# A change to a kernel

A Trainium2 kernel in raw Bass. Each change is traced through the code before it is run; then its result is given, and at the end why.

## The inputs

From the reference program:

~~~python
kernel_name = 'mk_xattn_ffn_d1_seqx_r4_08d96b'
~~~

The reference program's inputs, by name, type and shape:

~~~text
x: float32 [16, 256, 256]
ctx_1024: float32 [16, 256, 256]
L0_xattn_w_q: float32 [256, 256]
L0_xattn_w_k: float32 [256, 256]
L0_xattn_w_v: float32 [256, 256]
L0_xattn_w_o: float32 [256, 256]
L0_ffn_q_node_w: float32 [15, 256]
L0_ffn_q_node_b: float32 [15]
L0_ffn_q_w1: float32 [16, 256, 64]
L0_ffn_q_b1: float32 [16, 64]
L0_ffn_q_w2: float32 [16, 64, 256]
L0_ffn_q_b2: float32 [16, 256]
L0_ffn_k_node_w: float32 [15, 256]
L0_ffn_k_node_b: float32 [15]
L0_ffn_k_w1: float32 [16, 256, 64]
L0_ffn_k_b1: float32 [16, 64]
L0_ffn_k_w2: float32 [16, 64, 256]
L0_ffn_k_b2: float32 [16, 256]
L0_ffn_v_node_w: float32 [15, 256]
L0_ffn_v_node_b: float32 [15]
L0_ffn_v_w1: float32 [16, 256, 64]
L0_ffn_v_b1: float32 [16, 64]
L0_ffn_v_w2: float32 [16, 64, 256]
L0_ffn_v_b2: float32 [16, 256]
~~~

## The kernel

This version passes the check below. Parts that the changes do not touch are left out, as marked.

~~~python
from contextlib import ExitStack
import concourse.bass as bass
import numpy as np
from concourse import mybir
FP, BF, FR, I32 = mybir.dt.float32, mybir.dt.bfloat16, mybir.dt.float32r, mybir.dt.int32
ALU, ACT, AX = mybir.AluOpType, mybir.ActivationFunctionType, mybir.AxisListType
P = 128
NB, S, D = 16, 256, 256
T = S // P
C = D // P
NH = 16
DK = D // NH
# ... lines 13 to 16 left out
TREES, LEAVES, NODES, HID = 3, 16, 15, 64
TL = TREES * LEAVES
RUN = P
NTOK = NB * S
BLOCKS = (NTOK - LEAVES) // RUN + LEAVES
BLOCKS += -BLOCKS % 8
ROWS = BLOCKS * RUN
EPS = 1e-5
NEG = -3.0e38
SC = DK ** -0.5
SC2 = D ** -0.5
# ... lines 28 to 33 stand in the diff
W2, B1 = C * HID, C * HID + D
WROW = B1 + 1
HORDER = [8 * c + 2 * g + par for c in range(C) for par in range(HQ) for g in range(4)]
def build(nc, x, ctxT, wqT, wkT, wvT, woT, nodeT, nodeb, leafw1, leafw2, out):
    ctx = ExitStack()
    scope = ExitStack()
    with ctx:
        def sb(name, shape, dt=FP, at=ctx):
            return at.enter_context(nc.sbuf_tensor(name, shape, dt))
        def sem(name):
            return ctx.enter_context(nc.semaphore(name))
        def sems(name, n=2):
            return [sem(f"{name}{i}") for i in range(n)]
        xs_dram = [nc.dram_tensor(f"xs_dram{t}", [ROWS, D], FP, kind="Internal").ap() for t in range(TREES)]
        parts_dram = [nc.dram_tensor(f"parts_dram{i}", [2, C, 2, P, S], FP, kind="Internal").ap() for i in range(2)]
        ys_dram = [nc.dram_tensor(f"ys_dram{t}", [ROWS, D], FP, kind="Internal").ap() for t in range(TREES)]
        x1_dram = nc.dram_tensor("x1_dram", [NTOK, D], FP, kind="Internal").ap()
        ident = sb("ident", [P, P])
        identb = sb("identb", [P, P], BF)
# ... lines 53 to 66 stand in the diff
        def at(name, shape, dt=FP):
            return sb(name, shape, dt, scope)
# ... lines 69 to 75 stand in the diff
        xn = [at(f"xn{i}", [P, T, D]) for i in range(2)]
        xnT = at("xnT", [P, C * S])
        q_hi, q_lo, k_hi, k_lo = ([at(f"{n}{i}", [P, C, S], FR) for i in range(2)]
# ... lines 79 to 81 left out
        vp = [at(f"vp{i}", [P, T, NH, 32]) for i in range(2)]
        pt = at("pt", [P, NH, 384])
        mneg = [at(f"mneg{i}", [P, T, NH]) for i in range(2)]
        m_hi, m_lo = at("m_hi", [NH, S], FR), at("m_lo", [NH, S], FR)
        nd = [at(f"nd{i}", [P, C * S]) for i in range(HQ)]
        rden = [at(f"rden{i}", [P, T * C * 4]) for i in range(HQ)]
# ... lines 88 to 94 stand in the diff
        ve1, ve2, rs1, rs2 = (at(n, [P, T]) for n in ("ve1", "ve2", "rs1", "rs2"))
        mhalf = at("mhalf", [P, T])
        sc = at("sc", [P, T, TREES * NODES])
# ... lines 98 to 124 stand in the diff
        prT = [sb(f"prT{i}", [P, T, S]) for i in range(2)]
        m2, mb2, sum2, rsum2 = ([sb(f"{n}{i}", [P, T]) for i in range(2)]
                                for n in ("m2", "mb2", "sum2", "rsum2"))
        x1r = [sb(f"x1r{i}", [P, T, D]) for i in range(U)]
        res = [sb(f"res{i}", [P, T, D]) for i in range(U)]
# ... lines 130 to 152 stand in the diff
        q_in, k_in = sem("q_in"), sem("k_in")
        qk_in, v_in = sems("qk_in", U), sems("v_in", U)
        (idx_cp, tq_ps, qT_sb, tk_ps, kT_sb, s2_ps, m2_sb, mb2_sb, e2_sb, rs2_sb, pT_ps, pT_sb, o_ps,
         res_sb) = (sem(n) for n in ("idx_cp tq_ps qT_sb tk_ps kT_sb s2_ps m2_sb mb2_sb e2_sb rs2_sb "
                                     "pT_ps pT_sb o_ps res_sb").split())
        x1r_in, r_out = sems("x1r_in", U), sems("r_out", U)
        def ge(eng, semaphore, value):
            if not isinstance(value, int) or value > 0:
# ... lines 161 to 182 stand in the diff
        def _(sp):
            def load_x(b, s):
                ge(sp, xn_done, T * (b - 1))
                sp.dma_start(xt[s][:], x[bass.ds(b * S, S), :].rearrange("(t p) d -> p t d", p=P)).then_inc(x_in[s], 16)
            def load_c(b, s):
                ge(sp, v_ps, b - 1)
                sp.dma_start(ct[s][:], ctxT[bass.ds(b * D, D), :].rearrange("(c p) k -> p c k", p=P)).then_inc(c_in[s], 16)
# ... lines 190 to 192 left out
            def unload(b, n, s, m):
# ... lines 194 to 199 left out
                for r, part in enumerate((hi, lo)):
                    sp.dma_start(parts_dram[s][m, :, r].rearrange("c p k -> p c k"), part[s][:].bitcast(FP)).then_inc(unloaded[s], 16)
            def stack(b, s, r, ms=(0, 1)):
# ... lines 203 to 206 left out
                    return parts_dram[s][m, c, r0:r1].rearrange("r (d h e) k -> (r d) h e k", h=4, e=HQ)[:, :, par, :]
                for m, full, at_row, src in ((0, q4, 0, rows(0, 0, 2)), (0, q4, 2, rows(0, 1, 2)), (0, q4, 3, rows(0, 0, 1)),
# ... lines 209 to 216 stand in the diff
                    stack(b + 1, 1 - u, 2)
                if has(b, 1):
# ... lines 219 to 229 stand in the diff
                    ge(sp, x1_sb, b - 1)
                    sp.dma_start(x1_dram[bass.ds((b - 2) * S, S), :].rearrange("(t p) d -> p t d", p=P),
                                 x1[u][:]).then_inc(x1_out[u], 16)
                if has(b, 2):
                    sp.wait_ge(unloaded[u], 64 * (n + 1) + 32)
                    unload(b + 2, n + 1, u, 1)
                    stack(b + 2, u, 0, ms=(0,))
                    sp.wait_ge(unloaded[u], 64 * (n + 2))
                    stack(b + 2, u, 0, ms=(1,))
                if has(b, 3) and not early:
                    load_c(b + 3, 1 - u)
                if has(b, 2):
                    stack(b + 2, u, 1)
# ... lines 243 to 259 stand in the diff
                g = i * UP + w
                ge(sp, xbT_ps, g + 1 - UP)
                sp.dma_start(xb[w][:], pair_rows(xs_dram[tree], g - tree * PAIRB)).then_inc(xb_in[w], 16)
            def store_pair(tree, i, w):
                g = i * UP + w
                sp.wait_ge(y_sb, g + 1)
# ... lines 266 to 280 stand in the diff
                return ap[bass.ds(b * S, S), :].rearrange("(t p) d -> p t d", p=P)
            def load_qk(i, u):
# ... lines 283 to 285 left out
                for dst, src in ((qr, q_all), (kr, k_all)):
                    sp.dma_start(dst[u][:].rearrange("p t d -> p (t d)"),
                                 src[:, bass.ds(b, 1), :].rearrange("p o n -> p (o n)")).then_inc(qk_in[u], 16)
# ... lines 289 to 306 left out
                    load_x1r(i, u)
            for u in range(U):
# ... lines 309 to 315 stand in the diff
            def project(ps, w, actT):
# ... lines 317 to 321 left out
            def scores(b, n, u, j):
# ... lines 323 to 329 left out
                for e in range(2):
                    last = mm(S_BANKS[:, e, P:S + P], identb[:], mask2[:], start=False, stop=True)
                last.then_inc(s_ps, 1)
# ... lines 333 to 339 stand in the diff
                    t, ps, q, k = 2 * p + e, ST_BANKS[:, e, :], q4[u], k4[u]
                    mm(ps[:, 0:S], k[0:KM, t, 0:P], q[0:KM, t, :], start=True, stop=True)
                    last = mm(ps[:, S:S + P], k[0:KM, t, P:S], q[0:KM, t, P:S], start=True, stop=True)
# ... lines 343 to 365 left out
            def step(b, n, u):
                for j in range(PAIRS):
# ... lines 368 to 390 left out
                    if j == 2 and has(b, -3):
# ... lines 392 to 398 left out
                        mm(G6[:, 256:256 + TL], onesb[:], o[:, TL:2 * TL], start=False, stop=True
                           ).then_inc(rank_ps, 1)
                    if j == 3 and has(b, 2):
# ... lines 402 to 404 left out
                        project(G7, wk, lambda c: ct[u][:, c, :]).then_inc(k_ps, 1)
                    if j == 3 and has(b, -1):
# ... lines 407 to 419 stand in the diff
                        pe.wait_ge(kh_sb, upto(b, 2))
                        pe.wait_ge(kl_sb, upto(b, 2))
# ... lines 422 to 452 left out
                    if j == 7 and has(b, 3):
# ... lines 454 to 457 left out
                        for t in range(T):
                            for c in range(C):
                                last = nc.tensor.transpose(G6[:, c * S + t * P:c * S + t * P + P],
                                                           xn[1 - u][:, t, c * P:c * P + P], ident[:])
# ... lines 462 to 468 stand in the diff
                pe.wait_ge(xb_in[u], 16 * (i + 1))
# ... lines 470 to 564 left out
        def _(act):
# ... lines 566 to 575 left out
            def step(b, n, u):
                for j in range(PAIRS):
                    if j == 0 and has(b, 2):
                        act.wait_ge(xnT_ps, b + 3)
                        ge(act, q_ps, b + 2)
                        nc.scalar.copy(xnT[:], G6[:]).then_inc(xnT_sb, 1)
                    if j == 2 and has(b, 2):
                        act.wait_ge(q_ps, b + 3)
                        ge(act, unloaded[u], 64 * (n + 1))
                        nc.scalar.copy(q_hi[u][:].rearrange("p c k -> p (c k)"), G7[:]).then_inc(qh_sb, 1)
                    if j == 3 and has(b, -1):
                        weighed(b, 0)
                    if j == 7 and has(b, -1):
                        act.wait_ge(aT_ps, b)
                        ge(act, wo_ps, b - 1)
                        nc.scalar.copy(aT[:], W_BANKS[1][:]).then_inc(aT_sb, 1)
# ... lines 592 to 601 stand in the diff
                        act.wait_ge(xn2T_ps, b - 1)
                        ge(act, node_ps, b - 2)
                        nc.scalar.copy(xn2T[:], G6[:]).then_inc(xn2T_sb, 1)
                    if j == 6 and has(b, 1):
                        act.wait_ge(v_ps, b + 2)
                        ge(act, pv_ps, 4 * b)
                        nc.scalar.copy(vp[1 - u][:].rearrange("p t h c -> p (t h) c")[:, :, 0:DK],
                                       G7[:].rearrange("p (m c) -> p m c", c=DK)).then_inc(v_sb, 1)
                    if j >= LAG and has(b, 0):
                        exps(b, j - LAG)
                    if j < LAG and has(b, -1):
                        exps(b - 1, j + PAIRS - LAG)
                    if j == 1 and has(b, 0):
                        act.wait_ge(mh_sb, b + 1)
                        act.wait_ge(ml_sb, b + 1)
                        ge(act, st_ps, PAIRS * (b - 1))
                        act.dma_start(q4[u][KS:KS + 1, :, :].bitcast(FP), m_hi[:].bitcast(FP)).then_inc(m_row, 16)
                        act.dma_start(q4[u][KS + 1:KS + 2, :, :].bitcast(FP), m_lo[:].bitcast(FP)).then_inc(m_row, 16)
            for dst, src in ((wq, wqT), (wk, wkT), (wv, wvT), (wo, woT)):
                act.dma_start(dst[:], src.rearrange("(c p) n -> p c n", p=P)).then_inc(weights, 16)
# ... lines 622 to 628 stand in the diff
                act.wait_ge(xbT_ps, g + 1)
                ge(act, h_ps, g - 1)
                nc.scalar.copy(xbT[u % 2][:].rearrange("p c e k -> p (c e k)"), banks[u % 2][:]).then_inc(xbT_sb, 1)
# ... lines 632 to 684 left out
        def _(v):
# ... lines 686 to 731 left out
            def step(b, n, u):
                for j in range(PAIRS):
# ... lines 734 to 739 left out
                    if has(b, 1):
# ... lines 741 to 743 left out
                        for t, cols in ((1, slice(0, S)), (0, slice(S, S + P))):
                            last = nc.vector.tensor_reduce(mneg[1 - u][:, t, 2 * j:2 * j + 2], S_BANKS[:, :, cols],
                                                           axis=AX.X, op=ALU.max, negate=True)
# ... lines 747 to 749 left out
                    if j == 0 and has(b, 0):
                        v.wait_ge(mT_ps, b + 1)
                        ge(v, m_row, 32 * b)
                        nc.vector.tensor_copy(m_hi[:], G6[0:NH, 0:S]).then_inc(mh_sb, 1)
                        v.wait_ge(mh_sb, b + 1)
                        nc.vector.tensor_tensor(m_lo[:], G6[0:NH, 0:S], m_hi[:].bitcast(FP), ALU.subtract).then_inc(ml_sb, 1)
                    if j == 2 and has(b, 2):
                        low_part(b, u, q_hi, q_lo, qh_sb, ql_sb)
# ... lines 758 to 769 stand in the diff
                        low_part(b, u, k_hi, k_lo, kh_sb, kl_sb)
                    if j == 4 and has(b, -1):
# ... lines 772 to 778 stand in the diff
                nc.vector.tensor_tensor(sc[:], G6[:, 0:128].rearrange("p (t m) -> p t m", t=T)[:, :, 0:TREES * NODES],
                                        ndb[:], ALU.add).then_inc(sc_sb, 1)
                v.wait_ge(sc_sb, b - 1)
                scr = sc[:].rearrange("p t (r m) -> p (t r) m", m=NODES)
                nc.vector.tensor_scalar(g2[:, :, :, 1], scr, 0.0, None, ALU.is_ge).then_inc(g_step, 1)
                nc.vector.tensor_scalar(g2[:, :, :, 0], scr, 0.0, None, ALU.is_lt).then_inc(g_step, 1)
                v.wait_ge(g_step, 2 * (b - 1))
                R = T * TREES
                src = g2[:, :, 0, :]
                for lvl, (dst, done) in enumerate(((l2[:], lvl2), (l3[:], lvl3),
# ... lines 789 to 857 stand in the diff
            v.wait_ge(hT_pad, 4)
            for u in range(2):
# ... lines 860 to 881 stand in the diff
                ge(v, s2_ps, b - 1)
# ... lines 883 to 921 left out
            finals(NB // U - 1, False)
        @block.gpsimd
# ... lines 924 to 933 stand in the diff
            pool.affine_select(out=m2v, in_=m2v, compare_op=ALU.is_ge, fill=NEG, base=0,
# ... lines 935 to 943 stand in the diff
                apart(gp)
                pool.tensor_scalar(ve[:], mv[:, :, 1], EPS, None, ALU.add).then_inc(var_sem, 1)
                gp.wait_ge(var_sem, b + 1)
                pool.tensor_tensor(rs[:], ve[:], mhalf[:], ALU.pow).then_inc(rstd_sem, 1)
            def select(b, p):
                gp.wait_ge(exp_sb, PAIRS * b + p + 1)
                apart(gp)
                for cols in (slice(0, P), slice(S, S + P)):
                    dg = pt[:, 2 * p:2 * p + 2, cols]
# ... lines 953 to 960 stand in the diff
                        rsqrt(b + 3, aggr1, mv1, ve1, var1, rs1, rstd1, (xn_done, T * (b + 3)))
                    if j >= LAG and has(b, 0):
# ... lines 963 to 992 stand in the diff
                    gp.indirect_dma_start(rows_all[:, t // T, (t % T) * D:(t % T) * D + D], None, ys_dram[tree],
                                          bass.IndirectOffsetOnAxis(ap=place[:, m:m + 1], axis=0)).then_inc(done, 16)
            for s in range(UP):
                gp.wait_ge(y_out[s], 16 * TREES * PAIRB // UP)
            def gather(i, u):
# ... lines 998 to 1000 left out
                pool.tensor_copy(pidx[u][:], place[:, bass.ds(b * T * TREES, T * TREES)]).then_inc(idx_cp, 1)
# ... lines 1002 to 1013 left out
def kernel(**a):
# ... lines 1015 to 1019 left out
    leafw1 = f["w1"].reshape(TREES, LEAVES, C, P, HID).transpose(0, 3, 1, 2, 4).reshape(TREES, P, LEAVES, C * HID)
    leafw2 = np.zeros((TREES, HID + 1, LEAVES, D + 1), np.float32)
# ... lines 1022 to 1042 left out
~~~

## The check

Each version is built for the chip and then run in the instruction-level simulator with its race detector on. The run must end, and the outputs must be finite and agree with the reference within bounds. A version can fail by a data race, a semaphore race, a deadlock, NaN or inf, wrong values, a read of memory that it has not written, or a refusal by the build. The simulator fills memory that was never written with NaN and refuses most reads of bytes that still belong to an earlier tile.

## Change 1, to the kernel above

~~~diff
--- before.py
+++ after.py
@@ -28,6 +28,9 @@
 PAIRS = NH // 2
 STACKS = 5
 LAG = 3
+RING = 3
+NAL = 22
+PIECES = 4
 U = 4
 UP = 4
 PAIRB = BLOCKS // 2
@@ -53,14 +56,24 @@
         mask2 = sb("mask2", [P, 2 * P], BF)
         trib = sb("trib", [P, P], BF)
         onesb = sb("onesb", [P, P], BF)
-        xn2 = sb("xn2", [P, NB, T * D])
-        onehot = sb("onehot", [P, NB, T * TL], BF)
-        rank = sb("rank", [P, NB, T * TREES])
-        count = sb("count", [P, TL])
-        PAD = LEAVES // 2
-        run = [sb(f"run{i}", [P, TREES, PAD + LEAVES]) for i in range(5)]
-        count_i = [sb(f"count_i{i}", [P, TREES, LEAVES], I32) for i in range(3)]
+        xn2s = [sb(f"xn2s{i}", [P, T, D]) for i in range(RING)]
+        zero = sb("zero", [P, D])
+        wl0 = sb("wl0", [P, LEAVES, WROW])
         place = sb("place", [P, NB * T * TREES], I32)
+        cnt = [sb(f"cnt{i}", [P, TL]) for i in range(2)]
+        cnt_i = sb("cnt_i", [P, TL], I32)
+        pages = [sb(f"pages{i}", [P, TL], I32) for i in range(2)]
+        ends = [sb(f"ends{i}", [P, TL]) for i in range(2)]
+        shift = [sb(f"shift{i}", [P, TL]) for i in range(2)]
+        smask, lidx, npg, npsum, first, moved, delta, dstep, inside0, inside1, owner, owned = (
+            sb(n, [P, TL]) for n in ("smask", "lidx", "npg", "npsum", "first", "moved", "delta", "dstep",
+                                     "inside0", "inside1", "owner", "owned"))
+        pgno_i, lidx_i = sb("pgno_i", [P, 1], I32), sb("lidx_i", [P, TL], I32)
+        pgno = sb("pgno", [P, 1])
+        rk, over, jump, base, row, own = (sb(n, [P, T, TL]) for n in ("rk", "over", "jump", "base", "row", "own"))
+        placef = sb("placef", [P, T * TREES])
+        leafcol = sb("leafcol", [P, TREES])
+        leafdiag = sb("leafdiag", [P, TREES, BLOCKS], BF)
         blockleaf = sb("blockleaf", [P, TREES * BLOCKS], I32)
         pairs = [ctx.enter_context(nc.psum_tensor(f"banks{i}", [P, 2, 512], FP)) for i in range(4)]
         banks = [pairs[i // 2][:, i % 2, :] for i in range(8)]
@@ -69,7 +82,6 @@
         wq, wk, wv, wo = (at(n, [P, C, D]) for n in ("wq", "wk", "wv", "wo"))
         ndT = at("ndT", [P, C, TREES * NODES])
         ndb = at("ndb", [P, T, TREES * NODES])
-        zero = at("zero", [P, D])
         xt = [at(f"xt{i}", [P, T, D]) for i in range(2)]
         ct = [at(f"ct{i}", [P, C, S]) for i in range(2)]
         xr = [at(f"xr{i}", [P, T, D]) for i in range(2)]
@@ -88,7 +100,6 @@
         arow = at("arow", [P, T, D])
         aT = at("aT", [P, C * S])
         x1 = [at(f"x1{i}", [P, T, D]) for i in range(2)]
-        xn2s = [at(f"xn2s{i}", [P, T, D]) for i in range(2)]
         xn2T = at("xn2T", [P, C * S])
         st1, st2 = at("st1", [P, T, 6]), at("st2", [P, T, 6])
         mv1, mv2 = at("mv1", [P, T, 2]), at("mv2", [P, T, 2])
@@ -98,27 +109,17 @@
         g2 = at("g2", [P, T * TREES, NODES, 2])
         l2, l3 = at("l2", [P, T * TREES, 4]), at("l3", [P, T * TREES, 8])
         oh = [at(f"oh{i}", [P, T * TREES * LEAVES], BF) for i in range(2)]
-        rk = at("rk", [P, T, TL])
-        rp = at("rp", [P, T, TL])
         scope.close()
         wb = [sb(f"wb{i}", [P, 2, WROW]) for i in range(UP)]
         xb = [sb(f"xb{i}", [P, 2, D]) for i in range(UP)]
         xbT = [sb(f"xbT{i}", [P, C, 2, P]) for i in range(2)]
         hT = [[sb(f"hT{i}_{e}", [P, P]) for e in range(2)] for i in range(2)]
         yb = [sb(f"yb{i}", [P, 2, D]) for i in range(UP)]
-        iota_i = sb("iota_i", [P, BLOCKS], I32)
-        q_all = sb("q_all", [P, NB, T * D])
+        q_all, k_all = (sb(n, [P, NB, T * D]) for n in ("q_all", "k_all"))
         ffn = ExitStack()
-        wl = sb("wl", [P, TL, WROW], FP, ffn)
-        iota_b = sb("iota_b", [P, BLOCKS], FP, ffn)
-        offs = sb("offs", [P, TREES, LEAVES], FP, ffn)
-        tmp_p = sb("tmp_p", [P, NB * T, TL], FP, ffn)
-        placef = sb("placef", [P, NB * T, TREES], FP, ffn)
-        cmp_b = sb("cmp_b", [P, TREES, BLOCKS, LEAVES], FP, ffn)
-        leaff = sb("leaff", [P, TREES * BLOCKS], FP, ffn)
+        wl = [wl0] + [sb(f"wl{t}", [P, LEAVES, WROW], FP, ffn) for t in range(1, TREES)]
         ffn.close()
         pidx = [sb(f"pidx{i}", [P, T * TREES], I32) for i in range(U)]
-        k_all = xn2
         qr, kr, vr = ([sb(f"{n}{i}", [P, T, D]) for i in range(U)] for n in ("qr", "kr", "vr"))
         qT, kT = ([sb(f"{n}{i}", [P, C * S]) for i in range(2)] for n in ("qT", "kT"))
         pr = [sb(f"pr{i}", [P, T, S]) for i in range(2)]
@@ -130,23 +131,24 @@
         consts, weights = sem("consts"), sem("weights")
         wt_late, w_pad = sems("wt_late", TREES), sem("w_pad")
         x_in, c_in, xr_in = sems("x_in"), sems("c_in"), sems("xr_in")
-        zeroed = sem("zeroed")
+        zeroed_first, zeroed = sem("zeroed_first"), sems("zeroed")
         (stats1, aggr1, var1, rstd1, xn_done, xnT_ps, xnT_sb, q_ps, qh_sb, ql_sb, k_ps, kh_sb, kl_sb,
          v_ps, v_sb, s_ps, max_sb, mT_ps, mh_sb, ml_sb, st_ps, exp_sb, sel_sb, pv_ps, nd_sb, ndT_ps, rden_sb, a_sb, aT_ps, aT_sb,
-         wo_ps, x1_sb, stats2, aggr2, var2, rstd2, xn2_sb, xn2_kept, xn2T_ps, xn2T_sb, node_ps, sc_sb,
-         g_step, lvl2, lvl3, oh_sb, oh_kept, rank_ps, rk_sb, rp_sb, rank_kept, count_up) = (
+         wo_ps, x1_sb, stats2, aggr2, var2, rstd2, xn2_sb, xn2T_ps, xn2T_sb, node_ps, sc_sb,
+         g_step, lvl2, lvl3, oh_sb, rank_ps, alloc, alloc_const) = (
             sem(n) for n in
             ("stats1 aggr1 var1 rstd1 xn_done xnT_ps xnT_sb q_ps qh_sb ql_sb k_ps kh_sb kl_sb "
              "v_ps v_sb s_ps max_sb mT_ps mh_sb ml_sb st_ps exp_sb sel_sb pv_ps nd_sb ndT_ps rden_sb a_sb aT_ps aT_sb "
-             "wo_ps x1_sb stats2 aggr2 var2 rstd2 xn2_sb xn2_kept xn2T_ps xn2T_sb node_ps sc_sb "
-             "g_step lvl2 lvl3 oh_sb oh_kept rank_ps rk_sb rp_sb rank_kept count_up").split())
+             "wo_ps x1_sb stats2 aggr2 var2 rstd2 xn2_sb xn2T_ps xn2T_sb node_ps sc_sb "
+             "g_step lvl2 lvl3 oh_sb rank_ps alloc alloc_const").split())
         stacked = [sems(f"stacked_r{r}_") for r in range(4)]
         unloaded = sems("unloaded")
         passed = sem("passed")
         m_row, k_ones = sem("m_row"), sem("k_ones")
         x1_out = sems("x1_out")
-        route, iotas, placed, leaves = sem("route"), sem("iotas"), sem("placed"), sem("leaves")
-        scat = sems("scat", TREES)
+        owned_sb, leafcol_sb, leafdiag_sb, leaf_ps, leaves = (
+            sem(n) for n in "owned_sb leafcol_sb leafdiag_sb leaf_ps leaves".split())
+        scat = [sems(f"scat{t}_", RING) for t in range(TREES)]
         (xbT_ps, xbT_sb, h_ps, h_sb, y_ps, y_sb, w_cp, hT_one, hT_pad) = (
             sem(n) for n in "xbT_ps xbT_sb h_ps h_sb y_ps y_sb w_cp hT_one hT_pad".split())
         xb_in, y_out = sems("xb_in", UP), sems("y_out", UP)
@@ -161,22 +163,23 @@
                 eng.wait_ge(semaphore, value)
         def apart(eng):
             eng.sem_inc(passed)
-        def pipeline(step, eng):
-            for b in range(-3, 6):
+        def pipeline(step):
+            for b in range(-3, NB + 3):
                 step(b, b // 2, b % 2)
-            with eng.Fori(3, NB // 2 - 2) as i:
-                for u in range(2):
-                    step(i * 2 + u, i, u)
-            for b in range(NB - 4, NB + 3):
-                step(b, b // 2, b % 2)
+        def zero_from(b):
+            return 3 * (b + 2) if b <= 4 else 18 + 2 * (b - 4)
+        def al(m, k):
+            return NAL * m + k
+        def scattered(eng, tree, m):
+            eng.wait_ge(scat[tree][m % RING], 16 * T * (m // RING + 1))
         def has(b, k):
-            return not isinstance(b, int) or 0 <= b + k < NB
+            return 0 <= b + k < NB
         def upto(b, k):
-            return min(b + k + 1, NB) if isinstance(b, int) else b + (k + 1)
+            return min(b + k + 1, NB)
         def ge_edge(eng, semaphore, b, k):
-            if isinstance(b, int):
-                ge(eng, semaphore, upto(b, k))
-        NCONST = 17
+            ge(eng, semaphore, upto(b, k))
+        NCONST = 12
+        NALC = 11
         S_BANKS, ST_BANKS, W_BANKS, G6, G7 = pairs[0], pairs[1], banks[4:6], banks[6], banks[7]
         block = ctx.enter_context(nc.Block())
         @block.sync
@@ -209,8 +212,18 @@
                                              (1, k4, 0, rows(1, 0, 2)), (1, k4, 2, rows(1, 0, 2))):
                     if m in ms:
                         sp.dma_start(full[s][DK * at_row:DK * at_row + src.shape[0], hs, :].bitcast(FP), src).then_inc(stacked[r][s], 16)
+            def zero_pages(b):
+                k = 3 if b <= 3 else 2
+                done = zeroed_first if b <= 3 else zeroed[b % 2]
+                for tree in range(TREES):
+                    sp.dma_start(xs_dram[tree][zero_from(b) * RUN:zero_from(b + 1) * RUN, :].rearrange("(p r) d -> p r d", p=P),
+                                 zero[:].unsqueeze(1).to_broadcast([P, k, D])).then_inc(done, 16)
             def step(b, n, u):
-                early = isinstance(b, int) and b == -3
+                early = b == -3
+                if b == 0:
+                    sp.dma_start(wl0[:, :, 0:W2], leafw1[0]).then_inc(wt_late[0], 16)
+                    sp.wait_ge(w_pad, 1)
+                    sp.dma_start(wl0[0:HID + 1, :, W2:WROW], leafw2[0]).then_inc(wt_late[0], 16)
                 if has(b, 3) and not early:
                     load_x(b + 3, 1 - u)
                 if has(b, 1):
@@ -219,11 +232,8 @@
                     stack(b + 1, 1 - u, 3)
                 if has(b, 2):
                     unload(b + 2, n + 1, u, 0)
-                if has(b, 1):
-                    k = ROWS // NB
-                    for tree in range(TREES):
-                        sp.dma_start(xs_dram[tree][bass.ds((b + 1) * k, k), :].rearrange("(p r) d -> p r d", p=P),
-                                     zero[:].unsqueeze(1).to_broadcast([P, k // P, D])).then_inc(zeroed, 16)
+                if b >= -2:
+                    zero_pages(b)
                 if has(b, -1):
                     load_xr(b - 1, 1 - u)
                 if has(b, -2):
@@ -243,17 +253,14 @@
             load_x(0, 0)
             load_c(0, 0)
             sp.wait_ge(consts, NCONST)
-            pipeline(step, sp)
-            sp.wait_ge(count_up, NB)
-            sp.wait_ge(xn2_kept, NB)
+            pipeline(step)
             for s in range(2):
                 sp.wait_ge(x1_out[s], 16 * (NB // 2))
-            sp.wait_ge(zeroed, 16 * NB * TREES)
-            for t in range(TREES):
-                ts = slice(t * LEAVES, (t + 1) * LEAVES)
-                sp.dma_start(wl[:, ts, 0:W2], leafw1[t]).then_inc(wt_late[t], 16)
+            def load_table(t, k):
+                ls = slice(k * LEAVES // PIECES, (k + 1) * LEAVES // PIECES)
+                sp.dma_start(wl[t][:, ls, 0:W2], leafw1[t, :, ls, :]).then_inc(wt_late[t], 16)
                 sp.wait_ge(w_pad, t + 1)
-                sp.dma_start(wl[0:HID + 1, ts, W2:WROW], leafw2[t]).then_inc(wt_late[t], 16)
+                sp.dma_start(wl[t][0:HID + 1, ls, W2:WROW], leafw2[t, :, ls, :]).then_inc(wt_late[t], 16)
             def pair_rows(ap, g):
                 return ap[bass.ds(g * 2 * RUN, 2 * RUN), :].rearrange("(o p) d -> p o d", p=P)
             def load_pair(tree, i, w):
@@ -266,15 +273,19 @@
                 sp.dma_start(pair_rows(ys_dram[tree], g - tree * PAIRB), yb[w][:]).then_inc(y_out[w], 16)
             K = PAIRB // UP
             for tree in range(TREES):
-                sp.wait_ge(scat[tree], 16 * NB * T)
-                for w in range(UP):
-                    load_pair(tree, tree * K, w)
-                    if tree > 0:
-                        store_pair(tree - 1, tree * K - 1, w)
-                with sp.Fori(tree * K + 1, (tree + 1) * K) as i:
+                if tree == 0:
+                    sp.wait_ge(zeroed[0], 16 * TREES * 8)
+                    sp.wait_ge(zeroed[1], 16 * TREES * 7)
+                for m in range(NB - RING, NB):
+                    scattered(sp, tree, m)
+                for i in range(tree * K, tree * K + K):
                     for w in range(UP):
                         load_pair(tree, i, w)
-                        store_pair(tree, i - 1, w)
+                        if i > 0:
+                            store_pair((i - 1) // K, i - 1, w)
+                        if tree == 0 and i > 0 and w % 2 == 1 and (i - 1) * UP // 2 + w // 2 < 2 * PIECES:
+                            k = (i - 1) * UP // 2 + w // 2
+                            load_table(1 + k // PIECES, k % PIECES)
             for w in range(UP):
                 store_pair(TREES - 1, TREES * K - 1, w)
             def rows(ap, b):
@@ -309,7 +320,6 @@
                 store_final(NB // U - 1, u)
             for u in range(U):
                 sp.wait_ge(r_out[u], 16 * (NB // U))
-            sp.wait_ge(zeroed, 16 * NB * TREES)
         @block.tensor
         def _(pe):
             mm = nc.tensor.matmul
@@ -333,7 +343,7 @@
             def scores_T(b, u, p):
                 if p == 0:
                     pe.wait_ge(m_row, 32 * (b + 1))
-                    if isinstance(b, int) and b in (0, 1):
+                    if b in (0, 1):
                         pe.wait_ge(k_ones, b + 1)
                 ge(pe, exp_sb, PAIRS * b + p)
                 for e in range(2):
@@ -407,13 +417,13 @@
                         rows_of(b, 0)
                     if j == 4 and has(b, -2):
                         pe.wait_ge(xn2_sb, T * (b - 1))
-                        ge(pe, rk_sb, upto(b, -3))
-                        ge(pe, count_up, upto(b, -3))
+                        if has(b, -3):
+                            pe.wait_ge(alloc, al(b - 3, 3))
                         ge_edge(pe, ml_sb, b, 0)
                         for t in range(T):
                             for c in range(C):
                                 last = nc.tensor.transpose(G6[:, c * S + t * P:c * S + t * P + P],
-                                                           xn2s[u][:, t, c * P:c * P + P], ident[:])
+                                                           xn2s[(b - 2) % RING][:, t, c * P:c * P + P], ident[:])
                         last.then_inc(xn2T_ps, 1)
                     if j == 5 and has(b, 1):
                         pe.wait_ge(c_in[1 - u], 16 * (n + 1 + u))
@@ -462,7 +472,11 @@
                         last.then_inc(xnT_ps, 1)
             pe.wait_ge(consts, NCONST)
             pe.wait_ge(weights, 16 * 7)
-            pipeline(step, pe)
+            pipeline(step)
+            pe.wait_ge(leafdiag_sb, TREES)
+            pe.wait_ge(x1_sb, NB)
+            mm(G7[:, 0:TREES * BLOCKS], onesb[:], leafdiag[:].rearrange("p r b -> p (r b)"),
+               start=True, stop=True).then_inc(leaf_ps, 1)
             G = TREES * PAIRB
             def block_T(i, u):
                 g = i * UP + u
@@ -592,10 +606,6 @@
                     if j == 4 and has(b, 2):
                         act.wait_ge(k_ps, b + 3)
                         nc.scalar.copy(k_hi[u][:].rearrange("p c k -> p (c k)"), G7[:]).then_inc(kh_sb, 1)
-                    if j == 4 and has(b, -2):
-                        act.wait_ge(xn2_sb, T * (b - 1))
-                        nc.scalar.copy(xn2[:, bass.ds(b - 2, 1), :],
-                                       xn2s[u][:].rearrange("p t d -> p (t d)")).then_inc(xn2_kept, 1)
                     if j == 5 and has(b, -1):
                         weighed(b, 1)
                     if j == 5 and has(b, -2):
@@ -622,7 +632,7 @@
             act.dma_start(ndT[:], nodeT.rearrange("(c p) n -> p c n", p=P)).then_inc(weights, 16)
             for t in range(T):
                 act.dma_start(ndb[:, t, :], nodeb.to_broadcast([P, TREES * NODES])).then_inc(weights, 16)
-            pipeline(step, act)
+            pipeline(step)
             act.wait_ge(hT_one, 4)
             def copy_xT(i, u):
                 g = i * UP + u
@@ -758,12 +768,14 @@
                     if j == 2 and has(b, -2):
                         v.wait_ge(rstd2, b - 1)
                         ge(v, xn2T_ps, b - 3)
-                        ge(v, xn2_kept, b - 3)
+                        if b - 2 >= RING:
+                            for r in range(TREES):
+                                scattered(v, r, b - 2 - RING)
                         for t in range(T):
-                            nc.vector.tensor_scalar(xn2s[u][:, t, :], x1[u][:, t, :], mv2[:, t, 0:1],
+                            nc.vector.tensor_scalar(xn2s[(b - 2) % RING][:, t, :], x1[u][:, t, :], mv2[:, t, 0:1],
                                                     rs2[:, t:t + 1], ALU.subtract, ALU.mult).then_inc(xn2_sb, 1)
-                    if j == 3 and has(b, -3):
-                        ranks(b, n, u)
+                    if j >= 3 and has(b, -3):
+                        allocate(b - 3, j)
                     if j == 3 and has(b, 3):
                         norm_in(b + 3, n + 1 + u, 1 - u)
                     if j == 4 and has(b, 2):
@@ -772,7 +784,7 @@
                         divide(b, 0)
                     if j == 5 and has(b, 3):
                         norm_out(b + 3, 1 - u)
-                    if j == 5 and isinstance(b, int) and b in (-3, -2):
+                    if j == 5 and b in (-3, -2):
                         nc.vector.memset(k4[b + 3][KS:KM, :, :].bitcast(FP), 1.0).then_inc(k_ones, 1)
             def tree(b, n, u):
                 v.wait_ge(node_ps, b - 1)
@@ -789,69 +801,86 @@
                                                    (oh[u][:].rearrange("p (r l) -> p r l", l=LEAVES), oh_sb))):
                     m = 2 << lvl
                     if done is oh_sb:
-                        ge(v, oh_kept, b - 3)
                         ge(v, rank_ps, b - 3)
-                        ge(v, rp_sb, b - 3)
+                        if b >= 4:
+                            v.wait_ge(alloc, al(b - 4, 18))
                     nc.vector.tensor_tensor(dst.rearrange("p r (m e) -> p r m e", e=2),
                                             src.unsqueeze(3).to_broadcast([P, R, m, 2]),
                                             g2[:, :, m - 1:2 * m - 1, :], ALU.mult).then_inc(done, 1)
                     if done is not oh_sb:
                         v.wait_ge(done, b - 1)
                     src = dst
-            def ranks(b, n, u):
-                v.wait_ge(rank_ps, b - 2)
-                ge(v, count_up, b - 3)
-                ge(v, oh_sb, b - 2)
-                nc.vector.tensor_tensor(rk[:], G6[:, 128:256].rearrange("p (t m) -> p t m", t=T)[:, :, 0:TL],
-                                        count[:].unsqueeze(1).to_broadcast([P, T, TL]), ALU.add).then_inc(rk_sb, 1)
-                v.wait_ge(rk_sb, b - 2)
-                nc.vector.tensor_tensor(rp[:].rearrange("p t m -> p (t m)"), rk[:].rearrange("p t m -> p (t m)"),
-                                        oh[1 - u][:], ALU.mult).then_inc(rp_sb, 1)
-                nc.vector.tensor_tensor(count[:], count[:], G6[:, 256:256 + TL], ALU.add).then_inc(count_up, 1)
-                v.wait_ge(rp_sb, b - 2)
-                nc.vector.tensor_reduce(rank[:, bass.ds(b - 3, 1), :], rp[:].rearrange("p t (r l) -> p (t r) l", l=LEAVES),
-                                        axis=AX.X, op=ALU.add).then_inc(rank_kept, 1)
-                nc.vector.tensor_copy(onehot[:, bass.ds(b - 3, 1), :], oh[1 - u][:]).then_inc(oh_kept, 1)
+            def allocate(m, j):
+                s = m % 2
+                tt, ts, stt = nc.vector.tensor_tensor, nc.vector.tensor_scalar, nc.vector.scalar_tensor_tensor
+                def by_half(tile):
+                    return tile[:].unsqueeze(1).to_broadcast([P, T, TL])
+                if j == 3:
+                    if m == 0:
+                        v.wait_ge(alloc_const, NALC)
+                    v.wait_ge(rank_ps, m + 1)
+                    ge(v, alloc, al(m, 0))
+                    tt(rk[:], G6[:, 128:256].rearrange("p (t m) -> p t m", t=T)[:, :, 0:TL], by_half(cnt[s]),
+                       ALU.add).then_inc(alloc, 1)
+                    stt(cnt_i[:], G6[:, 256:256 + TL], float(RUN - 1), cnt[s][:], ALU.add, ALU.add).then_inc(alloc, 1)
+                    tt(cnt[1 - s][:], G6[:, 256:256 + TL], cnt[s][:], ALU.add).then_inc(alloc, 1)
+                if j == 4:
+                    v.wait_ge(alloc, al(m, 2))
+                    ts(pages[1 - s][:], cnt_i[:], RUN.bit_length() - 1, None, ALU.logical_shift_right).then_inc(alloc, 1)
+                    stt(over[:], rk[:], 1.0 / RUN, by_half(pages[s]), ALU.mult, ALU.is_ge).then_inc(alloc, 1)
+                    v.wait_ge(alloc, al(m, 4))
+                    tt(npg[:], pages[1 - s][:], pages[s][:], ALU.subtract).then_inc(alloc, 1)
+                    v.wait_ge(alloc, al(m, 6))
+                    nc.vector.tensor_tensor_scan(npsum[:], smask[:], npg[:], 0.0, ALU.mult, ALU.add).then_inc(alloc, 1)
+                if j == 5:
+                    v.wait_ge(alloc, al(m, 7))
+                    last = ends[s][:].rearrange("p (r l) -> p r l", l=LEAVES)[:, :, LEAVES - 1:LEAVES]
+                    tt(ends[1 - s][:].rearrange("p (r l) -> p r l", l=LEAVES), npsum[:].rearrange("p (r l) -> p r l", l=LEAVES),
+                       last.to_broadcast([P, TREES, LEAVES]), ALU.add).then_inc(alloc, 1)
+                    v.wait_ge(alloc, al(m, 8))
+                    tt(first[:], ends[1 - s][:], npg[:], ALU.subtract).then_inc(alloc, 1)
+                    v.wait_ge(alloc, al(m, 9))
+                    tt(moved[:], first[:], pages[s][:], ALU.subtract).then_inc(alloc, 1)
+                    v.wait_ge(alloc, al(m, 10))
+                    tt(delta[:], moved[:], shift[s][:], ALU.subtract).then_inc(alloc, 1)
+                if j == 6:
+                    v.wait_ge(alloc, al(m, 11))
+                    tt(jump[:], over[:], by_half(delta), ALU.mult).then_inc(alloc, 1)
+                    stt(dstep[:], npg[:], 0.0, delta[:], ALU.is_gt, ALU.mult).then_inc(alloc, 1)
+                    v.wait_ge(alloc, al(m, 12))
+                    tt(base[:], jump[:], by_half(shift[s]), ALU.add).then_inc(alloc, 1)
+                    v.wait_ge(alloc, al(m, 13))
+                    tt(shift[1 - s][:], shift[s][:], dstep[:], ALU.add).then_inc(alloc, 1)
+                    v.wait_ge(alloc, al(m, 14))
+                    stt(row[:], base[:], float(RUN), rk[:], ALU.mult, ALU.add).then_inc(alloc, 1)
+                    ts(inside0[:], first[:], pgno[:, 0:1], None, ALU.is_le).then_inc(alloc, 1)
+                    v.wait_ge(alloc, al(m, 16))
+                    tt(own[:].rearrange("p t m -> p (t m)"), row[:].rearrange("p t m -> p (t m)"), oh[s][:],
+                       ALU.mult).then_inc(alloc, 1)
+                    v.wait_ge(alloc, al(m, 17))
+                    stt(inside1[:], ends[1 - s][:], pgno[:, 0:1], inside0[:], ALU.is_gt, ALU.mult).then_inc(alloc, 1)
+                    v.wait_ge(alloc, al(m, 18))
+                    nc.vector.tensor_reduce(placef[:],
+                                            own[:].rearrange("p t (r l) -> p (t r) l", l=LEAVES),
+                                            axis=AX.X, op=ALU.add).then_inc(alloc, 1)
+                    v.wait_ge(alloc, al(m, 19))
+                    tt(owner[:], owner[:], inside1[:], ALU.add).then_inc(alloc, 1)
+                    v.wait_ge(alloc, al(m, 20))
+                    nc.vector.tensor_copy(place[:, m * T * TREES:(m + 1) * T * TREES], placef[:]).then_inc(alloc, 1)
             v.wait_ge(consts, NCONST)
             v.wait_ge(weights, 16 * 7)
-            pipeline(step, v)
-            steps = [0]
-            def done(ins):
-                steps[0] += 1
-                ins.then_inc(route, 1)
-                v.wait_ge(route, steps[0])
-            v.wait_ge(count_up, NB)
-            v.wait_ge(rank_kept, NB)
-            v.wait_ge(oh_kept, NB)
-            shift = RUN.bit_length() - 1
-            done(nc.vector.tensor_scalar(count_i[0][:].rearrange("p r l -> p (r l)"), count[:], float(RUN - 1), None, ALU.add))
-            done(nc.vector.tensor_scalar(count_i[1][:], count_i[0][:], shift, None, ALU.logical_shift_right))
-            done(nc.vector.tensor_scalar(count_i[2][:], count_i[1][:], shift, None, ALU.logical_shift_left))
-            done(nc.vector.tensor_copy(run[0][:, :, PAD:], count_i[2][:]))
-            for k in range(4):
-                w, a, o = 1 << k, run[k], run[k + 1]
-                done(nc.vector.tensor_tensor(o[:, :, PAD:], a[:, :, PAD:], a[:, :, PAD - w:PAD - w + LEAVES], ALU.add))
-            done(nc.vector.tensor_tensor(offs[:], run[4][:, :, PAD:], run[0][:, :, PAD:], ALU.subtract))
+            pipeline(step)
+            v.wait_ge(alloc, al(NB, 0))
+            nc.vector.tensor_tensor(owned[:], owner[:], lidx[:], ALU.mult).then_inc(owned_sb, 1)
+            v.wait_ge(owned_sb, 1)
+            nc.vector.tensor_reduce(leafcol[:], owned[:].rearrange("p (r l) -> p r l", l=LEAVES), axis=AX.X,
+                                    op=ALU.add).then_inc(leafcol_sb, 1)
+            v.wait_ge(leafcol_sb, 1)
             for r in range(TREES):
-                ls = slice(r * LEAVES, (r + 1) * LEAVES)
-                done(nc.vector.tensor_tensor(tmp_p[:, :, ls], onehot[:].rearrange("p b (t m) -> p (b t) m", t=T)[:, :, ls],
-                                             offs[:, r, :].unsqueeze(1).to_broadcast([P, NB * T, LEAVES]), ALU.mult))
-                done(nc.vector.tensor_reduce(placef[:, :, r], tmp_p[:, :, ls], axis=AX.X, op=ALU.add))
-                nc.vector.tensor_tensor(place[:].rearrange("p (t r) -> p t r", r=TREES)[:, :, r], placef[:, :, r],
-                                        rank[:].rearrange("p b (t r) -> p (b t) r", r=TREES)[:, :, r],
-                                        ALU.add).then_inc(placed, 1)
-            v.wait_ge(iotas, 1)
-            done(nc.vector.tensor_copy(iota_b[:], iota_i[:]))
-            for r in range(TREES):
-                last = nc.vector.tensor_tensor(cmp_b[:, r], iota_b[:].unsqueeze(2).to_broadcast([P, BLOCKS, LEAVES]),
-                                               run[4][:, r, PAD:].unsqueeze(1).to_broadcast([P, BLOCKS, LEAVES]), ALU.is_ge)
-                done(last)
-            done(nc.vector.tensor_reduce(leaff[:], cmp_b[:].rearrange("p r b l -> p (r b) l"), axis=AX.X, op=ALU.add))
-            for r in range(TREES):
-                bs = slice(r * BLOCKS, (r + 1) * BLOCKS)
-                last = nc.vector.tensor_scalar(blockleaf[:, bs], leaff[:, bs], float(LEAVES - 1), float(r * LEAVES),
-                                               ALU.min, ALU.add)
-            last.then_inc(leaves, 1)
+                nc.vector.tensor_scalar(leafdiag[:, r, :], ident[:, 0:BLOCKS], leafcol[:, r:r + 1], None,
+                                        ALU.mult).then_inc(leafdiag_sb, 1)
+            v.wait_ge(leaf_ps, 1)
+            nc.vector.tensor_copy(blockleaf[:], G7[:, 0:TREES * BLOCKS]).then_inc(leaves, 1)
             for u in range(2):
                 for e in range(2):
                     nc.vector.memset(hT[u][e][HID:P, :], 0.0).then_inc(hT_pad, 1)
@@ -860,22 +889,22 @@
                 for e in range(2):
                     nc.vector.memset(hT[u][e][HID:HID + 1, :], 1.0).then_inc(hT_one, 1)
             v.wait_ge(leaves, 1)
-            def take_weights(i, u):
+            def take_weights(tree, i, u):
                 g = i * UP + u
                 for e in range(2):
-                    leaf = v.value_load(blockleaf[0:1, bass.ds(2 * g + e, 1)], min_val=0, max_val=TL - 1)
+                    leaf = v.value_load(blockleaf[0:1, bass.ds(2 * g + e, 1)], min_val=0, max_val=LEAVES - 1)
                     if e == 0:
                         ge(v, y_ps, g - UP + 1)
-                    nc.vector.tensor_copy(wb[u][:, e, :], wl[:, bass.ds(leaf, 1), :].rearrange("p o n -> p (o n)")
+                    nc.vector.tensor_copy(wb[u][:, e, :], wl[tree][:, bass.ds(leaf, 1), :].rearrange("p o n -> p (o n)")
                                           ).then_inc(w_cp, 1)
             K = PAIRB // UP
             for tree in range(TREES):
-                v.wait_ge(wt_late[tree], 32)
+                v.wait_ge(wt_late[tree], 32 if tree == 0 else 32 * PIECES)
                 for u in range(UP):
-                    take_weights(tree * K, u)
+                    take_weights(tree, tree * K, u)
                 with v.Fori(tree * K + 1, (tree + 1) * K) as i:
                     for u in range(UP):
-                        take_weights(i, u)
+                        take_weights(tree, i, u)
             def copy_kT(i, u):
                 b = i * U + u
                 v.wait_ge(tk_ps, b + 1)
@@ -924,10 +953,9 @@
         def _(gp):
             pool = nc.gpsimd
             for tile, value in ((ident, 0.0), (mask2, 0.0), (trib, 1.0), (onesb, 1.0), (mhalf, -0.5), (zero, 0.0),
-                                (count, 0.0), (vp[0], 1.0), (vp[1], 1.0), (run[0], 0.0), (run[1], 0.0),
-                                (run[2], 0.0), (run[3], 0.0)):
+                                (vp[0], 1.0), (vp[1], 1.0)):
                 pool.memset(tile[:], value).then_inc(consts, 1)
-            gp.wait_ge(consts, 13)
+            gp.wait_ge(consts, 8)
             pool.affine_select(out=ident[:], in_=ident[:], compare_op=ALU.not_equal, fill=1.0, base=0,
                                pattern=[[-1, P]], channel_multiplier=1).then_inc(consts, 1)
             m2v = mask2[:].rearrange("p (e k) -> p e k", e=2)
@@ -935,9 +963,21 @@
                                pattern=[[0, 2], [-1, P]], channel_multiplier=1).then_inc(consts, 1)
             pool.affine_select(out=trib[:], in_=trib[:], compare_op=ALU.is_gt, fill=0.0, base=0,
                                pattern=[[1, P]], channel_multiplier=-1).then_inc(consts, 1)
-            gp.wait_ge(consts, 16)
+            gp.wait_ge(consts, 11)
             pool.tensor_copy(identb[:], ident[:]).then_inc(consts, 1)
             gp.wait_ge(consts, NCONST)
+            def late_consts():
+                for tile, value in ((cnt[0], 0.0), (pages[0], 0), (ends[0], 0.0), (shift[0], 0.0), (owner, 0.0), (smask, 1.0)):
+                    pool.memset(tile[:], value).then_inc(alloc_const, 1)
+                pool.iota(pgno_i[:], pattern=[[0, 1]], base=0, channel_multiplier=1).then_inc(alloc_const, 1)
+                pool.iota(lidx_i[:], pattern=[[0, TREES], [1, LEAVES]], base=0, channel_multiplier=0).then_inc(alloc_const, 1)
+                gp.wait_ge(alloc_const, 8)
+                pool.memset(smask[:].rearrange("p (r l) -> p r l", l=LEAVES)[:, :, 0:1], 0.0).then_inc(alloc_const, 1)
+                pool.tensor_copy(pgno[:], pgno_i[:]).then_inc(alloc_const, 1)
+                pool.tensor_copy(lidx[:], lidx_i[:]).then_inc(alloc_const, 1)
+                gp.wait_ge(alloc_const, 11)
+                pool.memset(wl0[HID:P, :, W2:WROW], 0.0).then_inc(w_pad, 1)
+                gp.wait_ge(w_pad, 1)
             def rsqrt(b, aggr, mv, ve, var_sem, rs, rstd_sem, prev_read):
                 gp.wait_ge(aggr, T * (b + 1))
                 ge(gp, *prev_read)
@@ -953,8 +993,22 @@
                     last = pool.affine_select(out=dg, in_=dg, compare_op=ALU.is_ge, fill=0.0, base=0,
                                               pattern=[[0, 2], [1, P]], channel_multiplier=-1)
                 last.then_inc(sel_sb, 1)
+            def scatter(m, tree):
+                if m == 0:
+                    gp.wait_ge(zeroed_first, 16 * TREES * 6)
+                else:
+                    gp.wait_ge(zeroed[(m + 3) % 2], 16 * TREES * ((m + 1) // 2))
+                gp.wait_ge(alloc, al(m, 22))
+                for t in range(T):
+                    k = (m * T + t) * TREES + tree
+                    gp.indirect_dma_start(xs_dram[tree], bass.IndirectOffsetOnAxis(ap=place[:, k:k + 1], axis=0),
+                                          xn2s[m % RING][:, t, :], None).then_inc(scat[tree][m % RING], 16)
             def step(b, n, u):
                 for j in range(PAIRS):
+                    if j == 7 and b == -2:
+                        late_consts()
+                    if j in (0, 2, 4) and has(b, -4):
+                        scatter(b - 4, j // 2)
                     if j == 1 and has(b, -2):
                         rsqrt(b - 2, aggr2, mv2, ve2, var2, rs2, rstd2, (xn2_sb, T * (b - 2)))
                     if j == 4 and has(b, 3):
@@ -963,30 +1017,16 @@
                         select(b, j - LAG)
                     if j < LAG and has(b, -1):
                         select(b - 1, j + PAIRS - LAG)
-            pipeline(step, gp)
-            gp.wait_ge(count_up, NB)
+            pipeline(step)
+            for tree in range(TREES):
+                scatter(NB - 1, tree)
             for s in range(2):
                 gp.wait_ge(x1_out[s], 16 * (NB // 2))
-            pool.iota(iota_i[:], pattern=[[RUN, BLOCKS]], base=0, channel_multiplier=0).then_inc(iotas, 1)
-            gp.wait_ge(xn2_kept, NB)
-            gp.wait_ge(iotas, 1)
-            for t in range(TREES):
-                pool.memset(wl[HID:P, t * LEAVES:(t + 1) * LEAVES, W2:WROW], 0.0).then_inc(w_pad, 1)
-            gp.wait_ge(zeroed, 16 * NB * TREES)
-            def scatter(tree):
-                gp.wait_ge(placed, tree + 1)
-                for t in range(NB * T):
-                    k = t * TREES + tree
-                    gp.indirect_dma_start(xs_dram[tree], bass.IndirectOffsetOnAxis(ap=place[:, k:k + 1], axis=0),
-                                          xn2[:, t // T, (t % T) * D:(t % T) * D + D], None).then_inc(scat[tree], 16)
-            for tree in range(TREES):
-                scatter(tree)
+            for t in range(1, TREES):
+                pool.memset(wl[t][HID:P, :, W2:WROW], 0.0).then_inc(w_pad, 1)
             for tree, (rows_all, done) in enumerate(((q_all, q_in), (k_all, k_in))):
                 for s in range(UP):
                     gp.wait_ge(y_out[s], 16 * (tree + 1) * PAIRB // UP)
-                if rows_all is xn2:
-                    for s in range(TREES):
-                        gp.wait_ge(scat[s], 16 * NB * T)
                 for t in range(NB * T):
                     m = t * TREES + tree
                     gp.wait_ge(y_ps, (tree + 1) * PAIRB + t * (PAIRB - 2) // (NB * T))
~~~

### Trace

1. The diff, hunk by hunk.
- Constants: RING=3, NAL=22, PIECES=4.
- Buffers: `xn2`, `onehot`, `rank`, `run` go. A 3-slot `xn2s`, a persistent `zero`, `wl0` and the allocator tiles come. `k_all` gets its own bytes, and `wl` becomes three tiles.
- Semaphores: `zeroed_first`, `zeroed[2]`, `alloc`, `alloc_const`, `scat[tree][3]` and the leaf chain.
- `pipeline` is unrolled over -3..18; NCONST=12.
- SP: `zero_pages`, early `wl0` load, table loads in pieces.
- PE: `alloc` wait before the G6 transposes, leaf matmul into G7.
- ACT: `xn2_kept` copy removed.
- DVE: `allocate` replaces `ranks` and the late routing.
- Pool: `late_consts`, scatters inside the pipeline.

2. Sizes. BLOCKS = 4080//128+16 = 47, padded to 48; PAIRB=24, K=6. Persistent SBUF goes from about 41.2 KB to 41.4 KB. The last phase is near 41420+100384+57504 = 199308 bytes, below about 212,800. Space closes.

3. Zeroing ranges. `zero_from(-2)`=0, `zero_from(3)`=15, `zero_from(4)`=18, `zero_from(5)`=20, `zero_from(19)`=48. Widths are 3 for b<=3 and 2 after, so all 48 pages are covered once. `zeroed_first` gets 6 steps x 3 trees. b=4..18 gives 8 even and 7 odd steps, matching `TREES * 8` and `TREES * 7`.

4. Are enough pages zero before scatter m? After m+1 batches a tree can own at most floor((256(m+1)-16)/128)+16 = 2m+17 pages. The wait for m covers b=m+3, so 18+2m pages. At m=1 it asks `zeroed[0]` for 48 (b=4); at m=11, 288 (b=14); at m=15, 384 (b=18). The bound holds. The rows are distinct, so the repeated-index hazard of the Trainium skill's DMA page does not arise.

5. Can a later zero DMA meet an earlier wait? Interior case: `zeroed[0]` at m=3 (Pool step 7) needs b=6; b=8 is issued after `unload(b + 2...)` for batch 10. Batch 10's normalisation needs Pool's `rsqrt` at step 7, j=4, behind `scatter` at j=0. That is ordered if `unload` waits for its data; those lines are left out.

6. Tail case: at SP step 18 no `unload` precedes `zero_pages(18)`. SP last waited for x1_sb>=16 at step 17. Pool's m=13 wait, 336, is at step 17. No printed line orders b=18 after that wait. The DMA page says completion is not FIFO per issuing engine, so this is a possible ambiguity. In time, b=16 is issued two steps earlier, and Pool, with no selects left after batch 15, waits at step 17 early. Batch 15's x1 chain separates them further. It stays open as a narrow risk on formal order.

7. Allocator counts: j=3 gives 1-3; j=4 gives 4-7; j=5 gives 8-11; j=6 gives 12-22. Reads against waits: `npg` waits 4 (`pages`), scan 6, `ends` 7, `first` 8, `moved` 9, `delta` 10, `jump` 11, `base` 12, `shift` 13, `row` 14, `own` 16, `inside1` 17, `placef` 18, `owner` 19, copy 20. Each needed write is covered, as the VectorE page requires for same-engine reads. The next batch starts with al(m,0), closing reuse of single tiles.

8. Values: a leaf with count 127 gaining 256 goes from 1 page to 3. `over` is rk/128>=1, and `moved=first-1`, so rk=128 lands at first*128. rk=127 keeps the old shift. Shift changes only where npg>0. `smask` zero at leaf 0 resets the scan per tree, and `ends` adds the previous tree total. Integers stay below 6144, exact in fp32. Mixed int32 and fp32 inputs convert on load; only one input comes from PSUM in each G6 operation.

9. First writes: `late_consts` makes 6 memsets + 2 iotas = 8, then 3 more = 11 = NALC, awaited at m=0. Batch 0 reads the old state from slot 0 of `cnt`, `pages`, `ends`, `shift`, all memset; slot 1 is written by batch 0 before it reads it. Ordinary constants: 8 memsets, 3 selects, one copy = 12.

10. G6: PE transposes at j=4 after `al(b - 3, 3)`, which covers all three G6 reads. `oh` slots: tree(b) overwrites batch b-4's slot after `al(b - 4, 18)`, the `own` multiply, and after rank_ps b-3. `oh[s]` with s=(b-3)%2 is `oh[1 - u]`. Closed.

11. `xn2s` ring: batch m writes slot m%3 after xn2T_ps and `scattered` for m-3. At vector step 5 that is m=0, scattered at Pool step 4, whose allocation ended at vector step 3. There is no cycle. Increments per slot are 32; batch m+3's scatter needs alloc m+3, after the vector wait, so this semaphore is not ambiguous. Final waits are 160, 160, 192 for m=13, 14, 15.

12. Reused memory. `iotas` once carried x1_out to DVE before the hT memsets; is hT over `x1`? hT sits 24704..26752 bytes past the scope start, over `xn[1]` and `xnT`; `x1` lies beyond q4, k4, vp and pt. The early vector writes do not touch it. `wl[1]`, `wl[2]` are padded after `scatter(NB - 1, ...)` and x1_out, and SP writes them after x1_out and the last scatters of tree 0. Closed.

13. Tables: `wl0` pad is w_pad 1, awaited before rows 0..64 load. Piece index for i=1..4 and w=1,3 runs 0..7, so each later table receives 8 DMAs = 128 = `32 * PIECES`. The loads do not depend on tree 1, so no deadlock.

14. Leaf map: `owner` is one-hot per page partition, `leafcol` is 0..15, exact in bf16. The ones matmul (144 columns) spreads it. `x1_sb` NB and leafdiag_sb 3 order G7; weight copies follow `leaves`, so FFN results needing weights cannot overwrite G7 before its read. Table index is now 0..15 per `wl[tree]`. Closed.

15. Scatter beside zeroing: scatter m touches pages below 18+2m while later zero DMAs write from there on, so real addresses are disjoint. A checker charging the indirect DMA with the whole tensor would object, but the old unordered scatters into one tensor passed.

16. Weighing: counts, values, memory and slots all close. The riskiest new access is the scatter into freshly zeroed pages, closed by `gp.wait_ge(zeroed[(m + 3) % 2], ...)`. The remaining doubt is step 6, the tail increments, with the indirect footprint second. The forecast is a narrow pass, with a semaphore race the likeliest failure.

Verdict before the run: it passes the check (chance of passing: 60 in 100).

### Result

The version passed the check. It also gave the right result on a Trainium2 chip.

## Why change 1 passed

A near version produced NaN or inf:

~~~text
NonfiniteError: xs_dram0 has 8960 nan elements, 13.671875%
~~~

From that version to this one (the hunks that bear on the fault; 2 others are left out):

~~~diff
--- before.py
+++ after.py
@@ -58,4 +58,5 @@
         onesb = sb("onesb", [P, P], BF)
         xn2s = [sb(f"xn2s{i}", [P, T, D]) for i in range(RING)]
+        zero = sb("zero", [P, D])
         wl0 = sb("wl0", [P, LEAVES, WROW])
         place = sb("place", [P, NB * T * TREES], I32)
@@ -131,4 +132,5 @@
         wt_late, w_pad = sems("wt_late", TREES), sem("w_pad")
         x_in, c_in, xr_in = sems("x_in"), sems("c_in"), sems("xr_in")
+        zeroed_first, zeroed = sem("zeroed_first"), sems("zeroed")
         (stats1, aggr1, var1, rstd1, xn_done, xnT_ps, xnT_sb, q_ps, qh_sb, ql_sb, k_ps, kh_sb, kl_sb,
          v_ps, v_sb, s_ps, max_sb, mT_ps, mh_sb, ml_sb, st_ps, exp_sb, sel_sb, pv_ps, nd_sb, ndT_ps, rden_sb, a_sb, aT_ps, aT_sb,
@@ -165,4 +167,6 @@
             for b in range(-3, NB + 3):
                 step(b, b // 2, b % 2)
+        def zero_from(b):
+            return 3 * (b + 2) if b <= 4 else 18 + 2 * (b - 4)
         def al(m, k):
             return NAL * m + k
@@ -209,4 +213,10 @@
                     if m in ms:
                         sp.dma_start(full[s][DK * at_row:DK * at_row + src.shape[0], hs, :].bitcast(FP), src).then_inc(stacked[r][s], 16)
+            def zero_pages(b):
+                k = 3 if b <= 3 else 2
+                done = zeroed_first if b <= 3 else zeroed[b % 2]
+                for tree in range(TREES):
+                    sp.dma_start(xs_dram[tree][zero_from(b) * RUN:zero_from(b + 1) * RUN, :].rearrange("(p r) d -> p r d", p=P),
+                                 zero[:].unsqueeze(1).to_broadcast([P, k, D])).then_inc(done, 16)
             def step(b, n, u):
                 early = b == -3
@@ -223,4 +233,6 @@
                 if has(b, 2):
                     unload(b + 2, n + 1, u, 0)
+                if b >= -2:
+                    zero_pages(b)
                 if has(b, -1):
                     load_xr(b - 1, 1 - u)
@@ -262,4 +274,7 @@
             K = PAIRB // UP
             for tree in range(TREES):
+                if tree == 0:
+                    sp.wait_ge(zeroed[0], 16 * TREES * 8)
+                    sp.wait_ge(zeroed[1], 16 * TREES * 7)
                 for m in range(NB - RING, NB):
                     scattered(sp, tree, m)
@@ -938,8 +953,8 @@
         def _(gp):
             pool = nc.gpsimd
-            for tile, value in ((ident, 0.0), (mask2, 0.0), (trib, 1.0), (onesb, 1.0), (mhalf, -0.5),
+            for tile, value in ((ident, 0.0), (mask2, 0.0), (trib, 1.0), (onesb, 1.0), (mhalf, -0.5), (zero, 0.0),
                                 (vp[0], 1.0), (vp[1], 1.0)):
                 pool.memset(tile[:], value).then_inc(consts, 1)
-            gp.wait_ge(consts, 7)
+            gp.wait_ge(consts, 8)
             pool.affine_select(out=ident[:], in_=ident[:], compare_op=ALU.not_equal, fill=1.0, base=0,
                                pattern=[[-1, P]], channel_multiplier=1).then_inc(consts, 1)
@@ -980,4 +995,8 @@
                 last.then_inc(sel_sb, 1)
             def scatter(m, tree):
+                if m == 0:
+                    gp.wait_ge(zeroed_first, 16 * TREES * 6)
+                else:
+                    gp.wait_ge(zeroed[(m + 3) % 2], 16 * TREES * ((m + 1) // 2))
                 gp.wait_ge(alloc, al(m, 22))
                 for t in range(T):
~~~

Each tree scatters NTOK = 4096 token rows into 48 × 128 = 6144 rows, so 2048 rows per tree receive no token. `load_pair` still reads every row, two pages at a time. The near version zeroes nothing. The message counts 8960 NaN elements, 13.671875% of 65536, and 65536 is one pair load of 256 rows × 256 elements. That is 35 unwritten rows in `xs_dram0`, likely the tails of the leaves' last pages.

In the passing version `zero_pages` covers pages 0 to 47 once over steps -2 to 18, and SP waits for `zeroed[0]` at 384 and `zeroed[1]` at 336 before its first load.

The opposite danger is a zero DMA landing on a token. After batch m at most 2m+17 pages are owned. `gp.wait_ge(zeroed[(m + 3) % 2], 16 * TREES * ((m + 1) // 2))` covers 18+2m pages before scatter m; for m = 0, `zeroed_first` at 288 covers 18 against 17. Later zero DMAs start at page 18+2m or above. The rule that never-written memory holds NaN is the stated check's. That queue order does not order two DMAs, so the semaphore must, is the DMA page's.

The trace in hindsight. The forecast was right. Steps 3 and 4 decided it: full coverage of 48 pages, and 18+2m zeroed against 2m+17 owned. The trace did not spell out that unfilled page tails are read by `load_pair`; the near run shows it. Step 5 rested on left-out `unload` lines. Step 15 guessed at how the checker charges an indirect DMA. The simulator pass settles that it raised neither that footprint nor step 6's tail increments as a race; the correct chip run does not prove step 6's order on every schedule.

To carry over. When a pre-zeroing of a scatter target is split up and moved into the pipeline, check that the pieces cover every row later read, including rows no token fills, and that each scatter waits for the zeroing of the highest page it can reach.
